# A change to a kernel

A Trainium2 kernel in raw Bass. Each change is traced through the code before it is run; then its result is given, and at the end why.

## The inputs

From the reference program:

~~~python
kernel_name = 'mk_xattn_ffn_d2_seqx_r2_418c9f'
~~~

The reference program's inputs, by name, type and shape:

~~~text
x: float32 [8, 100, 512]
ctx_1024: float32 [8, 722, 512]
L0_xattn_q_w: float32 [512, 512]
L0_xattn_q_b: float32 [512]
L0_xattn_k_w: float32 [512, 512]
L0_xattn_k_b: float32 [512]
L0_xattn_v_w: float32 [512, 512]
L0_xattn_v_b: float32 [512]
L0_xattn_o_w: float32 [512, 512]
L0_xattn_o_b: float32 [512]
L0_ffn_gamma: float32 [512]
L0_ffn_beta: float32 [512]
L0_ffn_Wg: float32 [8, 512]
L0_ffn_bg: float32 [8]
L0_ffn_W1: float32 [8, 2048, 512]
L0_ffn_b1: float32 [8, 2048]
L0_ffn_W2: float32 [8, 512, 2048]
L0_ffn_b2: float32 [8, 512]
L1_xattn_ln_g: float32 [512]
L1_xattn_ln_b: float32 [512]
L1_xattn_Wq: float32 [512, 1024]
L1_xattn_Wkv: float32 [512, 2048]
L1_xattn_Wm: float32 [512, 1024]
L1_xattn_Wo: float32 [1024, 512]
L1_xattn_bo: float32 [512]
L1_ffn_w_router: float32 [8, 512]
L1_ffn_w_gate: float32 [8, 1024, 512]
L1_ffn_w_up: float32 [8, 1024, 512]
L1_ffn_w_down: float32 [8, 512, 1024]
L1_ffn_ln_gamma: float32 [512]
L1_ffn_ln_beta: float32 [512]
~~~

## The kernel

This version passes the check below. Parts that the changes do not touch are left out, as marked.

~~~python
from contextlib import ExitStack
import numpy as np
import concourse.bass as bass
from concourse import mybir
F32 = mybir.dt.float32
F32R = mybir.dt.float32r
I32 = mybir.dt.int32
U32 = mybir.dt.uint32
ALU = mybir.AluOpType
ACT = mybir.ActivationFunctionType
AX = mybir.AxisListType.X
B, T, D, S = 8, 100, 512, 722
# ... lines 13 to 20 left out
H1, HD1 = 16, 64
INNER = H1 * HD1
IC = INNER // 128
KEYS = T + S
MB = [(T + 128 * i, min(128, KEYS - T - 128 * i)) for i in range(-(-S // 128))]
KB1 = [(0, T)] + MB
EPS = 1e-5
NEG = -1.0e30
class Steps:
    def __init__(self, eng, sem, first=0):
        self.eng, self.sem, self.first, self.n = eng, sem, first, 0
# ... lines 32 to 34 left out
    def settle(self):
        self.eng.wait_ge(self.sem, self.first + self.n)
# ... lines 37 to 42 left out
        self.ps = ctx.enter_context(nc.psum_tensor("banks", [128, 8, 512], F32))
        self.x = self.sb(ctx, "x_res", [T, B, D])
        self.ident = self.sb(ctx, "ident", [128, 128])
# ... lines 46 to 56 left out
    def sb(self, ctx, name, shape, dt=F32):
        return ctx.enter_context(self.nc.sbuf_tensor(name, shape, dt))
    def sem(self, name):
        self.sems.append(self.nc.alloc_semaphore(name=name))
        return self.sems[-1]
# ... lines 62 to 65 left out
def after(eng, sem, n):
    if type(n) is not int or n > 0:
        eng.wait_ge(sem, n)
def bc(ap, n):
    return ap.unsqueeze(len(ap.shape)).broadcast_to(list(ap.shape) + [n])
def aggregate(k, own, st, mv, rs, var_ready, some=range(B)):
# ... lines 72 to 84 left out
class RouteTiles:
# ... lines 86 to 111 left out
    def best_two(self, nc, own, b, logits, chosen):
# ... lines 113 to 123 left out
        nc.vector.tensor_scalar(self.neg[:], self.k.best[:, 0, b:b + 1], -1.0, None, ALU.mult).then_inc(chosen, 1)
    def exponentials(self, nc, act, b, chosen, raised, all_experts):
# ... lines 126 to 128 left out
        nc.scalar.activation(self.second[:], self.k.best[:, 1, b:b + 1], ACT.Exp, bias=self.neg[:]).then_inc(raised, 1)
    def weights(self, nc, dve, own, b, raised, all_experts, first, second, weighed):
# ... lines 131 to 136 left out
        nc.vector.tensor_tensor(second, first, self.second[:], ALU.mult).then_inc(weighed, 1)
# ... lines 138 to 171 left out
def front(k, ahead0):
    nc, a, ps = k.nc, k.a, k.ps
# ... lines 174 to 176 left out
    with ExitStack() as c:
# ... lines 178 to 192 left out
        kT = [k.sb(c, f"a0_kT{u}", [128, DC, 2 * T]) for u in range(2)]
        v = [k.sb(c, f"a0_v{u}", [T, D]) for u in range(2)]
        P = k.sb(c, "a0_P", [T, H0, T])
        PT = k.sb(c, "a0_PT", [T, H0, T])
        rec = k.sb(c, "a0_rec", [128, DC, T])
        y = k.sb(c, "a0_y", [128, DC, T])
        y_hi, y_lo = (k.sb(c, f"a0_y_{part}", [128, DC, T], F32R) for part in ("hi", "lo"))
        nmax = [k.sb(c, f"a0_nm{u}", [T, H0]) for u in range(2)]
# ... lines 201 to 225 left out
        pj, pjs = k.sem("a0_projected"), k.sem("a0_qk_ready")
# ... lines 227 to 249 left out
        with nc.Block() as block:
            @block.sync
            def _(sp):
# ... lines 253 to 299 left out
                for q in range(ahead0.LOADED):
# ... lines 301 to 305 left out
                    else:
                        x_out_of(range(4))
                        sp.wait_ge(pj, first_half(PAIRS - 1, "k") + 2)
                    sp.dma_start(ahead0.raw[q][:], a[ahead0.names[q][0]][ahead0.names[q][1]]).then_inc(raw_in[q], 16)
# ... lines 310 to 319 left out
            def _(pool):
                pool.memset(k.ident[:], 0.0).then_inc(made, 1)
# ... lines 322 to 338 left out
                def route_root(b):
                    pool.wait_ge(rva, b + 1)
                    pool.tensor_tensor(rrs[:, b, :], rrs[:, b, :], k.nhalf[:, 0:2], ALU.pow).then_inc(rstd, 1)
# ... lines 342 to 375 left out
            def _(pe):
# ... lines 377 to 388 left out
                def project_half(g, which, half):
# ... lines 390 to 402 left out
                    mm.then_inc(pj, 1)
# ... lines 404 to 423 left out
                def values(b):
# ... lines 425 to 430 left out
                    split_product(4, (ch[g % 2], cl[g % 2]), slice(T * i, T * i + T), wv).then_inc(vd, 1)
                def output(b):
# ... lines 433 to 436 left out
                    split_product(5, (y_hi, y_lo), slice(0, T), wo).then_inc(od, 1)
# ... lines 438 to 539 left out
            def _(dve):
# ... lines 541 to 546 left out
                def normalise_rows(b):
# ... lines 548 to 550 left out
                    nc.vector.tensor_scalar(xn[b % 2][:], k.x[:, b, :], mv[:, b, 0:1], rs[:, b:b + 1],
                                            ALU.subtract, ALU.mult).then_inc(xnr, 1)
                def projected(g, which, half):
                    if g == 0 and which == "q":
                        dve.wait_ge(qkb_in, 32)
                    dst, bias = (qT, qb) if which == "q" else (kT, kb)
                    if g >= 2:
                        dve.wait_ge(s, 2 * g - 2)
                    dve.wait_ge(pj, first_half(g, which) + half + 1)
                    m = slice(2 * half, 2 * half + 2)
                    nc.vector.tensor_tensor(dst[g % 2][:, m, :],
                                            ps[:, 6 + half, 0:4 * T].rearrange("p (m t) -> p m t", m=2),
                                            bc(bias[:, m], 2 * T), ALU.add).then_inc(pjs, 1)
# ... lines 564 to 571 left out
                def highest(b):
# ... lines 573 to 579 left out
                    nc.vector.tensor_scalar(nms[b % 2][:], nmax[b % 2][:], HD0 ** -0.5, None, ALU.mult).then_inc(nm, 1)
                def scaled(b):
# ... lines 582 to 584 left out
                    nc.vector.tensor_tensor(y[:].rearrange("p c t -> p (c t)"), ps[:, 4, 0:DC * T],
                                            rec[:].rearrange("p c t -> p (c t)"), ALU.mult).then_inc(yn, 1)
                    dve.wait_ge(yh, b + 1)
                    nc.vector.tensor_tensor(y_lo[:], y[:], y_hi[:].bitcast(F32), ALU.subtract).then_inc(yl, 1)
# ... lines 589 to 601 left out
                def route_rows(b):
                    dve.wait_ge(rstd, b + 1)
                    xb = k.x[:, b, :]
                    nc.vector.tensor_scalar(rows[:, b, 0:D], xb, rmv[:, b, 0:1], rrs[:, b, 0:1],
                                            ALU.subtract, ALU.mult).then_inc(rn, 1)
# ... lines 607 to 635 left out
                nc.vector.tensor_tensor(wgb[:], wg[:], bc(bet[:], E), ALU.mult).then_inc(wgs, 1)
# ... lines 637 to 695 left out
            def _(act):
                def turned_x(b, bank):
                    act.wait_ge(xt, b + 1)
                    i = b % 2
                    if b // 2 >= 2:
                        act.wait_ge(pj, first_half(b // 2 - 2, "q") + 2)
                    nc.scalar.copy(xT[b // 2 % 2][:, :, T * i:T * i + T],
                                   ps[:, bank, 0:DC * T].rearrange("p (c t) -> p c t", c=DC)).then_inc(xts, 1)
                def context_high(g):
# ... lines 705 to 707 left out
                    nc.scalar.copy(ch[g % 2][:], ctxT[g % 2][:]).then_inc(chd, 1)
                def weights_high(part, name):
                    act.wait_ge(w_in[name], 16)
                    nc.scalar.copy(part[0][:], w[name][:]).then_inc(whd, 1)
                def exponents(b):
                    act.wait_ge(nm, b + 1)
                    for q in range(4):
                        for f in range(4):
                            h = 4 * q + f
                            ins = nc.scalar.activation(P[:, h, :], ps[0:T, q, T * f:T * f + T], ACT.Exp,
                                                       bias=nms[b % 2][:, h:h + 1], scale=HD0 ** -0.5)
                        ins.then_inc(e, 1)
                def values(b):
                    act.wait_ge(vd, b + 1)
                    nc.scalar.copy(v[b % 2][:], ps[0:T, 4, :]).then_inc(vs, 1)
# ... lines 723 to 727 left out
                def attended_high(b):
                    act.wait_ge(yn, b + 1)
                    nc.scalar.copy(y_hi[:], y[:]).then_inc(yh, 1)
                def route_turned(b):
                    act.wait_ge(rt, b + 1)
                    nc.scalar.copy(rxT[:].rearrange("p c t -> p (c t)"), ps[:, 0, 0:DC * T]).then_inc(rx, 1)
                def rows_copied(b):
# ... lines 735 to 737 left out
                    nc.scalar.copy(rows2[:, b % COPIES, 0:D], rows[:, b, 0:D]).then_inc(copied, 1)
                def route_raised(b):
                    r.exponentials(nc, act, b, sel_r, raised, True)
                def expert_weights_high(i):
# ... lines 742 to 746 left out
                    nc.scalar.copy(ahead0.hi[i], ahead0.raw[i][:]).then_inc(e_hi, 1)
                act.wait_ge(made_more, 3)
                nc.scalar.copy(ident_r[:], k.ident[0:T, 0:T]).then_inc(rounded, 1)
                nc.scalar.copy(mask_r[:], mask[:].unsqueeze(1).broadcast_to([T, 4, T])).then_inc(rounded, 1)
# ... lines 751 to 779 left out
def experts(k, layer, first, s1=None):
    nc, a, ps = k.nc, k.a, k.ps
# ... lines 782 to 784 left out
    NB = 4 * FG
# ... lines 786 to 792 left out
    with ExitStack() as c:
# ... lines 794 to 797 left out
        raw, hi, lo = first.raw, parts("hi", first.hi), parts("lo", first.lo)
# ... lines 799 to 835 left out
        with nc.Block() as block:
            @block.sync
            def _(sp):
# ... lines 839 to 852 left out
                def load(j, e, chunks):
                    for g, i in chunks:
# ... lines 855 to 857 left out
                        sp.dma_start(raw[q % RAW][:], src.rearrange("o p c f -> (o p) c f")).then_inc(w_in[q], 16)
# ... lines 859 to 871 left out
                with sp.Fori(0, n) as j:
                    e = expert(j)
                    load(j, e, [(g, i) for g in range(1, FG) for i in range(CH) if (g, i) not in LATE])
                    if not gated:
                        sp.wait_ge(y_b, j * 2 + 1)
                        sp.dma_start(b2[:], a["b2"][bass.ds(e, 1), :].broadcast_to([128, D])).then_inc(b2_in, 16)
                    rows(j + 1)
                    load(j + 1, expert(j + 1), FIRST + LATE)
                if s1 is not None:
                    for n in range(s1.AHEAD):
                        sp.dma_start(s1.ahead(n), s1.chunk(a, n)).then_inc(ahead, 16)
                    sp.dma_start(s1.gam[:], a["ln_g"]).then_inc(ahead, 16)
                    sp.dma_start(s1.bet[:], a["ln_b"]).then_inc(ahead, 16)
# ... lines 885 to 976 left out
            def _(dve):
# ... lines 978 to 1007 left out
                def rows_low(j):
                    dve.wait_ge(xh_done, j + 1)
                    nc.vector.tensor_tensor(xl[:], xf[:], xh[:].bitcast(F32), ALU.subtract).then_inc(xl_done, 1)
# ... lines 1011 to 1018 left out
                with dve.Fori(0, n) as j:
                    for kb in range(NB):
                        dve.wait_ge(out_done, NB * j + USED + kb - 3)
                        if gated:
                            dve.wait_ge(a_done, NB * j + kb + 1 + 2)
                            nc.vector.tensor_tensor(hf[kb % 4][:], gt[kb % 2][:], ps[:, 2 + kb % 2, 0:CAP],
                                                    ALU.mult).then_inc(f_done, 1)
# ... lines 1026 to 1028 left out
                        nc.vector.tensor_tensor(hl[kb % 4][:], hf[kb % 4][:], hh[kb % 4][:].bitcast(F32),
                                                ALU.subtract).then_inc(h_done, 1)
# ... lines 1031 to 1039 left out
                    nc.vector.tensor_scalar(y[:, 0, :], ps[:, 4, :], label[:, 0, 1:2], None, ALU.mult).then_inc(y_v, 1)
                    dve.wait_ge(y_v, j + 2)
                    if not gated:
                        dve.wait_ge(b2_in, j * 16 + 16)
                        for s in range(2):
                            if s == 1:
                                dve.wait_ge(y_a, j + 2)
                            nc.vector.scalar_tensor_tensor(out=y[:, s, :], in0=b2[:], scalar=label[:, s, 1:2],
                                                           in1=y[:, s, :], op0=ALU.mult, op1=ALU.add).then_inc(y_b, 1)
# ... lines 1049 to 1053 left out
            def _(act):
# ... lines 1055 to 1063 left out
                def high(j, g, i):
# ... lines 1065 to 1067 left out
                    nc.scalar.copy(hi[g % 2][i], raw[q % RAW][:]).then_inc(hi_done, 1)
# ... lines 1069 to 1078 left out
                def rows_high(j):
# ... lines 1080 to 1082 left out
                    nc.scalar.copy(xh[:], xf[:]).then_inc(xh_done, 1)
                def labelled(j):
                    act.wait_ge(t_done, j + 2)
                    nc.scalar.copy(weight1[:], xs[:, 1, D + 1:W]).then_inc(label_a, 1)
# ... lines 1087 to 1095 left out
                with act.Fori(0, n) as j:
                    e = 0 if gated else act.value_load(k.table[0:1, bass.ds(j, 1)], min_val=0, max_val=E - 1)
                    for kb in range(NB):
# ... lines 1099 to 1103 left out
                        else:
                            nc.scalar.activation(hf[kb % 4][:], ps[:, kb % 4, 0:CAP], ACT.Gelu,
                                                 bias=b1[:, bass.ds(e * NB + kb, 1)]).then_inc(f_done, 1)
# ... lines 1107 to 1119 left out
def finish(k):
    nc, a = k.nc, k.a
    with ExitStack() as c:
# ... lines 1123 to 1133 left out
        with nc.Block() as block:
# ... lines 1135 to 1155 left out
            def _(dve):
                own = Steps(dve, own_v)
                def shift(b):
                    dve.wait_ge(ri, b + 1)
                    nc.vector.scalar_tensor_tensor(out=nm[:, b:b + 1], in0=mv[:, b, 0:1], scalar=-1.0, in1=rs[:, b:b + 1],
                                                   op0=ALU.mult, op1=ALU.mult).then_inc(ng, 1)
                def scale(b):
                    dve.wait_ge(un, b + 1)
                    nc.vector.tensor_tensor(u[b % 3][:], u[b % 3][:], lg[:], ALU.mult).then_inc(us, 1)
# ... lines 1165 to 1190 left out
class Attention1:
    AHEAD = 2
    def __init__(self, k, ctx):
        nc = k.nc
        self.q = nc.dram_tensor("own_q", (B, 128, IC, T), F32, kind="Internal").ap()
        self.kk = nc.dram_tensor("own_k", (B, 128, IC, T), F32, kind="Internal").ap()
# ... lines 1197 to 1206 left out
    def chunk(a, n):
        w, first = [(a["Wq"], 0), (a["Wkv"], 0), (a["Wkv"], INNER), (a["Wm"], 0)][n // 2]
        first += 512 * (n % 2)
        return w[:, first:first + 512].rearrange("(c p) n -> p c n", p=128)
def project(k, s1):
    nc, a, ps = k.nc, k.a, k.ps
    N = 4 * T
    with ExitStack() as c:
        CHUNKS = 8
        later = [k.sb(c, f"p_raw{n}", [128, DC, 512]) for n in range(4)]
        raw = [s1.ahead(n) if n < s1.AHEAD else later[n % 4][:] for n in range(CHUNKS)]
        hi = [k.sb(c, f"p_hi{u}", [128, DC, 512], F32R) for u in range(2)]
        lo = [k.sb(c, f"p_lo{u}", [128, DC, 512], F32R) for u in range(2)]
# ... lines 1220 to 1235 left out
        pj, st_a, st_v = k.sem("p_projected"), k.sem("p_staged_act"), k.sem("p_staged_dve")
# ... lines 1237 to 1242 left out
        with nc.Block() as block:
            @block.sync
            def _(sp):
# ... lines 1246 to 1248 left out
                for n in range(s1.AHEAD, CHUNKS):
                    if n >= s1.AHEAD + 4:
                        sp.wait_ge(lo_done, n - 3)
                    sp.dma_start(raw[n], s1.chunk(a, n)).then_inc(w_in[n], 16)
                for cc in range(2):
                    sp.dma_start(s1.craw[cc][:], a["ctxT"][0, 128 * cc:128 * cc + 128, :]).then_inc(ctx_in, 16)
                sp.wait_ge(ctx_in, 32)
            @block.gpsimd
            def _(pool):
# ... lines 1258 to 1269 left out
                for n in range(2):
                    for b in range(B):
                        u = b % 2
                        pool.wait_ge(v_st[u], 4 * n + b // 2 + 1)
                        pool.dma_start(s1.v[b][:, 512 * n:512 * n + 512], vst[u][:]).then_inc(v_out[u], 16)
# ... lines 1275 to 1277 left out
            def _(pe):
                pe.sem_inc(pj, 8)
# ... lines 1280 to 1290 left out
                for t in range(2):
                    for i in range(2):
                        pe.wait_ge(lo_done, 2 * t + i + 1)
                        for half in range(2):
                            if t == 0 and i == 0:
                                pe.wait_ge(xl_r, 4 * half + 4)
                            for m in range(4):
# ... lines 1298 to 1305 left out
                                mm.then_inc(pj, 1)
                                if t == 0 and job < 3:
                                    turn(5 + job)
                for n in range(2):
                    pe.wait_ge(lo_done, 4 + n + 1)
                    for b in range(B):
# ... lines 1312 to 1320 left out
                        mm.then_inc(pj, 1)
            def staged_v(eng, copy, u):
                def run(n):
                    for b in range(u, B, 2):
                        eng.wait_ge(pj, 8 + 32 + 8 * n + b + 1)
                        if 4 * n + b // 2 >= 1:
                            eng.wait_ge(v_out[u], 16 * (4 * n + b // 2))
                        copy(vst[u][:], ps[0:T, b % 4, :]).then_inc(v_st[u], 1)
                return run
            @block.vector
            def _(dve):
# ... lines 1332 to 1334 left out
                def low_of(n, dst, top):
                    dve.wait_ge(hi_done, n + 1)
                    nc.vector.tensor_tensor(dst, raw[n],
                                            top.bitcast(F32), ALU.subtract).then_inc(lo_done, 1)
# ... lines 1339 to 1350 left out
                def rows_low(b):
                    dve.wait_ge(xh_r, b + 1)
                    nc.vector.tensor_tensor(xl[:, :, T * b:T * b + T], xf[:, :, T * b:T * b + T],
                                            xh[:, :, T * b:T * b + T].bitcast(F32), ALU.subtract).then_inc(xl_r, 1)
                def rows_scaled(b):
                    dve.wait_ge(t_done, b + 1)
                    for cc in range(DC // 2, DC):
                        ins = nc.vector.tensor_scalar(xf[:, cc, T * b:T * b + T], ps[:, row_bank(b, cc), T * cc:T * cc + T],
                                                      s1.gam[:, cc:cc + 1], s1.bet[:, cc:cc + 1], ALU.mult, ALU.add)
                    ins.then_inc(xf_v, 1)
                for b in range(B):
# ... lines 1362 to 1366 left out
                    nc.vector.tensor_scalar(xn[b % 2][:], k.x[:, b, :], mv[:, b, 0:1], rs[:, b:b + 1],
                                            ALU.subtract, ALU.mult).then_inc(xn_r, 1)
# ... lines 1369 to 1375 left out
                for t in range(2):
                    for i in range(2):
                        for half in range(2):
                            dve.wait_ge(st_free, 4 * t + 2 * i + half + 1)
                            for m in (1, 3):
                                job = 8 * i + 4 * half + m
                                dve.wait_ge(pj, 16 * t + job + 8 + 1)
                                nc.vector.tensor_scalar(stage[half][:, :, m, :],
                                                        ps[:, m, 0:N].rearrange("p (b t) -> p b t", t=T),
                                                        scale[t], None, ALU.mult).then_inc(st_v, 1)
                            if half == 0:
                                if i == 0:
                                    low_of(2 * t + 1, lo[1][:], hi[1][:])
                                else:
                                    low_of(2 * t + 2, lo[0][:], hi[0][:])
                run = staged_v(dve, nc.vector.tensor_copy, 1)
                low_of(5, lo[1][:], hi[1][:])
                low_of(6, s1.wm[1][:, :, 0:512], s1.wm[0][:, :, 0:512])
                run(0)
                low_of(7, s1.wm[1][:, :, 512:1024], s1.wm[0][:, :, 512:1024])
                run(1)
            @block.scalar
            def _(act):
                act.sem_inc(st_a, 2)
                nc.scalar.copy(hi[0][:], raw[0]).then_inc(hi_done, 1)
                for b in range(B):
                    act.wait_ge(t_done, b + 1)
                    for cc in range(DC // 2):
                        ins = nc.scalar.activation(xf[:, cc, T * b:T * b + T], ps[:, row_bank(b, cc), T * cc:T * cc + T],
                                                   ACT.Identity, bias=s1.bet[:, cc:cc + 1], scale=s1.gam[:, cc:cc + 1])
# ... lines 1406 to 1408 left out
                    nc.scalar.copy(xh[:, :, T * b:T * b + T], xf[:, :, T * b:T * b + T]).then_inc(xh_r, 1)
                def high(n, dst):
                    if n >= s1.AHEAD:
                        act.wait_ge(w_in[n], 16)
                    nc.scalar.copy(dst, raw[n]).then_inc(hi_done, 1)
                for t in range(2):
                    for i in range(2):
                        for half in range(2):
                            act.wait_ge(st_free, 4 * t + 2 * i + half + 1)
                            for m in (0, 2):
                                job = 8 * i + 4 * half + m
                                act.wait_ge(pj, 16 * t + job + 8 + 1)
                                nc.scalar.activation(stage[half][:, :, m, :], ps[:, m, 0:N].rearrange("p (b t) -> p b t", t=T),
                                                     ACT.Identity, scale=scale[t]).then_inc(st_a, 1)
                            if half == 0:
                                if i == 0:
                                    act.wait_ge(pj, 16 * t + 8)
                                    high(2 * t + 1, hi[1][:])
                                else:
                                    act.wait_ge(pj, 16 * t + 16)
                                    high(2 * t + 2, hi[0][:])
                run = staged_v(act, nc.scalar.copy, 0)
                act.wait_ge(pj, 8 + 32)
                high(5, hi[1][:])
                high(6, s1.wm[0][:, :, 0:512])
                run(0)
                high(7, s1.wm[0][:, :, 512:1024])
                run(1)
class FirstWeights:
    LOADED = 3
    def __init__(self, k, ctx, layer, parts=None):
        L = f"e{layer}_"
        self.names = [("w1", 0), ("wout0", 0), ("w1", 1)] if layer == 0 else [("wgate", 0), ("wup", 0), ("wout1", 0)]
        self.raw = [k.sb(ctx, f"{L}raw{q}", [128, 4, 512]) for q in range(4 if layer == 0 else 3)]
        if parts is None:
            parts = [[k.sb(ctx, f"{L}{p}0_{i}", [128, 4, 512], F32R)[:] for i in range(2)] for p in ("hi", "lo")]
        self.hi, self.lo = parts
        self.xs = k.sb(ctx, f"e{layer}_xs", [128, 2, W]) if layer == 0 else None
def attend(k, s1, ahead1):
# ... lines 1448 to 1454 stand in the diff
    LOAD_AT = {0: (0, 1), 1: (2,), 2: (3,)}
    with ExitStack() as c:
# ... lines 1457 to 1466 stand in the diff
        nmax = k.sb(c, "a1_nmax", [T, H1])
        sums = k.sb(c, "a1_sums", [T, H1])
        rinv = k.sb(c, "a1_rinv", [T, H1])
        wg = k.sb(c, "r1_wg", [128, DC, E])
        mv = k.sb(c, "r1_mv", [T, B, 2])
        rs = k.sb(c, "r1_rs", [T, B])
        rows = [k.sb(c, f"r1_rows{u}", [T, W]) for u in range(2)]
        rows2 = craw[DC - 1][0:T, 0:W]
        rxT = k.sb(c, "r1_xT", [128, DC, T])
        ones = k.sb(c, "r1_ones", [T, T])
# ... lines 1477 to 1485 stand in the diff
        pt_a, pt_v = k.sem("a1_probT0_act"), k.sem("a1_probT1_dve")
        yd, ys = k.sem("a1_y"), k.sem("a1_yT_ready")
        o_in = k.sem("a1_o_in")
        od, os_, own_v = k.sem("a1_o"), k.sem("a1_added"), k.sem("a1_dve_own")
        w_in = k.sem("r1_w_in")
# ... lines 1491 to 1500 left out
        def two_banks(n):
            return ps[:, n:n + 2, :].rearrange("p a n -> p (a n)")
        def over_steps(eng, step):
            for b in range(B):
                for m in range(IC):
                    step(b, b % 2, m)
        def exists(p):
            return type(p) is not int or 0 <= p < PAIRS
        def later(b):
            return type(b) is not int or b < B - 1
        with nc.Block() as block:
            @block.sync
            def _(sp):
                def context(b, cc):
                    after(sp, cl_done, DC * (b - 1) + cc + 1)
                    if cc == DC - 1:
# ... lines 1517 to 1541 stand in the diff
                def step(b, u, m):
# ... lines 1543 to 1549 stand in the diff
                sp.wait_ge(raw_in[ahead1.LOADED - 1], 16)
            @block.gpsimd
            def _(pool):
                pool.memset(ones[:], 1.0).then_inc(made, 1)
                r.constants(pool, made)
# ... lines 1555 to 1563 stand in the diff
                    for j in range(2):
                        pool.indirect_dma_start(out=k.rows[1][:, :],
# ... lines 1566 to 1571 stand in the diff
            @block.tensor
            def _(pe):
                def memory(p, b, u, m, half, first=False):
                    if half == 0:
                        after(pe, k_a, p)
# ... lines 1577 to 1582 stand in the diff
                            pe.wait_ge(cl_done, DC * b + cc + 1)
                        cut = slice(128 * m, 128 * m + 128)
                        for t, (w, x) in enumerate(((s1.wm[0], ch[u]), (s1.wm[0], cl[u]), (s1.wm[1], ch[u]))):
                            mm = nc.tensor.matmul(ps[:, 6 + half, 0:wide], w[:, cc, cut], x[:, cc, start:start + wide],
                                                  start=cc == 0 and t == 0, stop=cc == DC - 1 and t == 2)
                    mm.then_inc(pj, 1)
                def memory_ahead(b, u, m, half):
                    if exists(IC * b + m + 2):
                        if m + 2 < IC:
                            memory(IC * b + m + 2, b, u, m + 2, half)
                        else:
                            memory(IC * b + m + 2, b + 1, 1 - u, m + 2 - IC, half)
                def turn_values(p, m):
                    pe.wait_ge(k_a, p + 1)
                    pe.wait_ge(k_v, p + 1)
                    if exists(p - 2):
                        pe.wait_ge(pt_v, p - 1)
                    else:
# ... lines 1601 to 1619 stand in the diff
                    if two == 0:
                        after(pe, v_done, p + 2 if exists(p + 1) else p + 1)
                    else:
# ... lines 1623 to 1636 stand in the diff
                        pe.wait_ge(ys, p)
                    for n, (first, size) in enumerate(KB1):
                        for two in range(2):
                            mm = nc.tensor.matmul(ps[HD1 * two:HD1 * two + HD1, 6, 384:384 + T],
                                                  v[s][0:size, n, HD1 * two:HD1 * two + HD1],
                                                  PT[two][0:size, n, :],
                                                  start=n == 0, stop=n == len(KB1) - 1)
                    mm.then_inc(yd, 1)
# ... lines 1645 to 1650 stand in the diff
                    for j in range(IC):
                        mm = nc.tensor.matmul(ps[0:T, 7, :], yT[:, j, :], s1.wo[:, j, :],
                                              start=j == 0, stop=j == IC - 1)
                    mm.then_inc(od, 1)
                def route_turn(b):
                    pe.wait_ge(rn, b + 1)
                    keys_copied(b + 1, TURN_AT)
                    for cc in range(DC):
                        mm = nc.tensor.transpose(ps[:, 7, T * cc:T * cc + T], rows[b % 2][:, 128 * cc:128 * cc + 128],
                                                 k.ident[0:T, 0:T])
# ... lines 1661 to 1670 left out
                def route_rank(b):
# ... lines 1672 to 1674 left out
                    keys_copied(b + 1, RANK_AT)
                    nc.tensor.matmul(ps[0:T, 7, 0:E], r.upper[:], r.sel[:], start=True, stop=True)
                    nc.tensor.matmul(ps[0:T, 7, E:2 * E], ones[:], r.sel[:], start=True, stop=True).then_inc(rk, 1)
                def back(b, m):
                    return (b, m - 1) if m >= 1 else (b - 1, IC - 1)
                def step(b, u, m):
                    p = IC * b + m
                    scores(p, b, m)
                    prev = exists(p - 1)
                    if prev:
                        turn(p - 1, back(b, m)[1], 0)
                    memory_ahead(b, u, m, 0)
                    if prev:
                        turn(p - 1, back(b, m)[1], 1)
                    if m == OUTPUT_AT + 1:
                        after(pe, os_, b)
                    if m == TURN_AT + 1:
                        after(pe, rx, b)
                    if m == LOGITS_AT + 1:
                        after(pe, lgc, b)
                    if m == (RANK_AT + 1) % IC:
                        after(pe, rkc, b - 1)
                    memory_ahead(b, u, m, 1)
                    if exists(p + 1):
                        turn_values(p + 1, (m + 1) % IC)
                    if m == OUTPUT_AT and b >= 1:
                        output(b - 1)
                    if prev:
                        attended(p - 1, *back(b, m))
                    if m == TURN_AT and b >= 1:
                        route_turn(b - 1)
                    if m == LOGITS_AT and b >= 1:
                        route_logits(b - 1)
                    if m == RANK_AT and b >= 1:
                        route_rank(b - 1)
# ... lines 1710 to 1715 left out
                over_steps(pe, step)
                for two in range(2):
                    turn(PAIRS - 1, IC - 1, two)
                attended(PAIRS - 1, B - 1, IC - 1)
# ... lines 1720 to 1724 left out
            def _(dve):
                def split(b, u, cc):
                    dve.wait_ge(ch_done, DC * b + cc + 1)
                    nc.vector.tensor_tensor(cl[u][:, cc, :], craw[cc][:], ch[u][:, cc, :].bitcast(F32), ALU.subtract)\
                        .then_inc(cl_done, 1)
# ... lines 1730 to 1737 stand in the diff
                    nc.vector.tensor_reduce(nmax[:, h:h + 1], two_banks(2 * two)[0:T, 0:KEYS], AX, ALU.max, negate=True)\
                        .then_inc(nm, 1)
                def normalise(p, m, two):
                    h = 2 * m + two
# ... lines 1742 to 1748 stand in the diff
                    to = PT[1]
                    nc.vector.tensor_copy(to[:, 0:5, :].rearrange("p n t -> p (n t)"), ps[:, 4, 0:5 * T])
                    nc.vector.tensor_copy(to[:, 5:7, :].rearrange("p n t -> p (n t)"), ps[:, 5, 0:2 * T])\
                        .then_inc(pt_v, 1)
                def add_output(b):
# ... lines 1754 to 1765 left out
                def route_rows(b):
                    dve.wait_ge(rstd, b + 1)
                    after(dve, scattered[b % 2], 16 * (b // 2))
                    nc.vector.tensor_scalar(rows[b % 2][:, 0:D], k.x[:, b, :], mv[:, b, 0:1], rs[:, b:b + 1],
                                            ALU.subtract, ALU.mult).then_inc(rn, 1)
# ... lines 1771 to 1778 left out
                def route_weights(b):
                    after(dve, scattered2, 16 * b)
# ... lines 1781 to 1784 left out
                def expert_weights_low(i):
                    dve.wait_ge(e_hi, i + 1)
                    nc.vector.tensor_tensor(ahead1.lo[i], ahead1.raw[i][:], ahead1.hi[i].bitcast(F32), ALU.subtract)
                def step(b, u, m):
                    p = IC * b + m
                    highest(p, m, 0)
                    highest(p, m, 1)
                    normalise(p, m, 0)
                    if exists(p - 1):
                        turned(p - 1, (m - 1) % IC)
# ... lines 1795 to 1800 stand in the diff
                        add_output(b - 1)
                    if m == STATS_AT and b >= 1:
                        route_stats(b - 1)
                    if m == ROWS_AT and b >= 1:
                        route_rows(b - 1)
                    if m == LOGITS_AT and b >= 1:
                        route_best(b - 1)
                    if m == RANK_AT and b >= 1:
                        route_slot(b - 1)
                        route_weights(b - 1)
                for cc in range(DC):
# ... lines 1812 to 1817 stand in the diff
                for i in range(len(ahead1.lo)):
                    expert_weights_low(i)
                add_output(B - 1)
                route_stats(B - 1)
                route_rows(B - 1)
# ... lines 1823 to 1826 left out
            @block.scalar
            def _(act):
                def split(b, u, cc):
                    act.wait_ge(craw_in[cc], 16 * b + 16)
                    nc.scalar.copy(ch[u][:, cc, :], craw[cc][:]).then_inc(ch_done, 1)
# ... lines 1832 to 1842 stand in the diff
                    to = PT[0]
                    nc.scalar.copy(to[:, 0:5, :].rearrange("p n t -> p (n t)"), ps[:, 4, 0:5 * T])
# ... lines 1845 to 1851 stand in the diff
                    act.wait_ge(yd, p + 1)
                    nc.scalar.copy(yT[:, m, :], ps[:, 6, 384:384 + T]).then_inc(ys, 1)
                def route_turned(b):
                    act.wait_ge(rt, b + 1)
                    nc.scalar.copy(rxT[:].rearrange("p c t -> p (c t)"), ps[:, 7, 0:DC * T]).then_inc(rx, 1)
                def rows_copied(b):
                    act.wait_ge(rn, b + 1)
                    after(act, scattered2, 16 * b)
                    act.wait_ge(cl_done, DC * min(b + 3, B))
                    nc.scalar.copy(rows2[:, 0:D], rows[b % 2][:, 0:D]).then_inc(copied, 1)
                def route_raised(b):
                    r.exponentials(nc, act, b, sel_r, raised, False)
                def expert_weights_high(i):
                    act.wait_ge(raw_in[i], 16)
                    act.wait_ge(pj, 2 * PAIRS)
                    nc.scalar.copy(ahead1.hi[i], ahead1.raw[i][:]).then_inc(e_hi, 1)
                def step(b, u, m):
                    p = IC * b + m
                    if exists(p - 1):
                        turned(p - 1, (m - 1) % IC)
                    exponent(p, m, 0)
                    exponent(p, m, 1)
                    if exists(p + 2):
                        keys(p + 2, (m + 2) % IC)
                    if exists(p + 1):
                        values(p + 1, (m + 1) % IC)
                    if exists(p - 1):
                        attended(p - 1, (m - 1) % IC)
                    if m == TURN_AT and b >= 1:
                        route_turned(b - 1)
                    if b == B - 1 and m == IC - 2:
                        expert_weights_high(0)
                    if m in SPLIT_AT and later(b):
                        split(b + 1, 1 - u, SPLIT_AT[m])
                    if m == COPY_AT and b >= 1:
                        rows_copied(b - 1)
                        route_raised(b - 1)
                for cc in range(DC):
                    split(0, 0, cc)
                for m in range(2):
                    keys(m, m)
                values(0, 0)
                over_steps(act, step)
                turned(PAIRS - 1, IC - 1)
                attended(PAIRS - 1, IC - 1)
                expert_weights_high(1)
                rows_copied(B - 1)
                route_turned(B - 1)
                route_raised(B - 1)
def build(nc, a):
    with ExitStack() as ctx:
        k = Core(nc, ctx, a)
        with ExitStack() as shared:
            s1 = Attention1(k, shared)
            with ExitStack() as c:
                first = FirstWeights(k, c, 0)
                front(k, first)
                k.end_stage()
                experts(k, 0, first, s1)
                k.end_stage()
            s1.context_weights(k, shared)
            project(k, s1)
            k.end_stage()
            first = FirstWeights(k, shared, 1, [[w[:, :, 512 * i:512 * i + 512] for i in range(2)] for w in s1.wm])
            attend(k, s1, first)
            k.end_stage()
            experts(k, 1, first)
# ... lines 1919 to 1953 left out
~~~

## The check

Each version is built for the chip and then run in the instruction-level simulator with its race detector on. The run must end, and the outputs must be finite and agree with the reference within bounds. A version can fail by a data race, a semaphore race, a deadlock, NaN or inf, wrong values, a read of memory that it has not written, or a refusal by the build. The simulator fills memory that was never written with NaN and refuses most reads of bytes that still belong to an earlier tile.

## Change 1, to the kernel above

~~~diff
--- before.py
+++ after.py
@@ -1448,7 +1448,8 @@
     nc, a, ps = k.nc, k.a, k.ps
     HALF = [(0, 362), (362, S - 362)]
     WIDE = [(0, 512), (512, KEYS - 512)]
-    SLOTS = 4
+    QK_SLOTS, V_SLOTS, P_SLOTS = 2, 3, 3
+    MEMORY = 2 * T
     PAIRS = B * IC
     OUTPUT_AT, STATS_AT, ROWS_AT, TURN_AT, LOGITS_AT, COPY_AT, RANK_AT = 1, 2, 3, 4, 5, 6, 7
     SPLIT_AT = {2 + cc: cc for cc in range(DC)}
@@ -1457,10 +1458,12 @@
         craw = s1.craw + [k.sb(c, f"a1_craw{u}", [128, S]) for u in range(2, DC)]
         ch = [k.sb(c, f"a1_ch{u}", [128, DC, S], F32R) for u in range(2)]
         cl = [k.sb(c, f"a1_cl{u}", [128, DC, S], F32R) for u in range(2)]
-        q = [k.sb(c, f"a1_q{u}", [128, T]) for u in range(SLOTS)]
-        kT = [k.sb(c, f"a1_kT{u}", [128, KEYS]) for u in range(SLOTS)]
-        v = [k.sb(c, f"a1_v{u}", [128, len(KB1), 128]) for u in range(SLOTS)]
-        P = [k.sb(c, f"a1_P{u}", [T, KEYS]) for u in range(4)]
+        own_qk = [k.sb(c, f"a1_own{u}", [128, 2, T]) for u in range(QK_SLOTS)]
+        qk_hi = [k.sb(c, f"a1_qk_hi{u}", [128, T + KEYS], F32R) for u in range(QK_SLOTS)]
+        qk_lo = [k.sb(c, f"a1_qk_lo{u}", [128, T + KEYS], F32R) for u in range(QK_SLOTS)]
+        mem = [k.sb(c, f"a1_mem{u}", [128, S]) for u in range(QK_SLOTS)]
+        v = [k.sb(c, f"a1_v{u}", [128, len(KB1), 128]) for u in range(V_SLOTS)]
+        P = [k.sb(c, f"a1_P{u}", [T, KEYS]) for u in range(P_SLOTS)]
         PT = [k.sb(c, f"a1_PT{u}", [128, len(KB1), T]) for u in range(2)]
         yT = k.sb(c, "a1_yT", [128, IC, T])
         bo = k.sb(c, "a1_bo", [T, D])
@@ -1477,9 +1480,11 @@
         r = RouteTiles(k, c, "r1_")
         craw_in = [k.sem(f"a1_craw_in{cc}") for cc in range(DC)]
         ch_done, cl_done = k.sem("a1_ch_done"), k.sem("a1_cl_done")
-        qk_in = [k.sem(f"a1_qk_in{s}") for s in range(SLOTS)]
-        v_in = [k.sem(f"a1_v_in{s}") for s in range(SLOTS)]
+        qk_in = [k.sem(f"a1_qk_in{s}") for s in range(QK_SLOTS)]
+        v_in = [k.sem(f"a1_v_in{s}") for s in range(V_SLOTS)]
+        own_hi, own_lo = k.sem("a1_own_hi_ready"), k.sem("a1_own_lo_ready")
         pj, k_a, k_v = k.sem("a1_projected"), k.sem("a1_keys_act"), k.sem("a1_keys_dve")
+        k_h, k_l = k.sem("a1_keys_hi_ready"), k.sem("a1_keys_lo_ready")
         vt, v_done = k.sem("a1_values_turned"), k.sem("a1_values_copied")
         sc, nm, ex = k.sem("a1_scores"), k.sem("a1_max"), k.sem("a1_exp")
         ri, pn, pt = k.sem("a1_rinv"), k.sem("a1_prob"), k.sem("a1_prob_turned")
@@ -1517,25 +1522,26 @@
                         after(sp, scattered2, 16 * (b - 2))
                     sp.dma_start(craw[cc][:], a["ctxT"][bass.ds(b, 1), 128 * cc:128 * cc + 128, :]
                                  .rearrange("b p s -> p (b s)")).then_inc(craw_in[cc], 16)
-                def own(b, m):
-                    b, m = b + m // IC, m % IC
-                    p, s = IC * b + m, m % SLOTS
+                def own_queries_keys(p):
                     if not exists(p):
                         return
-                    after(sp, sc, p - SLOTS + 1)
-                    sp.dma_start(q[s][:], s1.q[bass.ds(b, 1), :, m, :].rearrange("b p t -> p (b t)"))\
-                        .then_inc(qk_in[s], 16)
-                    sp.dma_start(kT[s][:, 0:T], s1.kk[bass.ds(b, 1), :, m, :].rearrange("b p t -> p (b t)"))\
-                        .then_inc(qk_in[s], 16)
-                    after(sp, yd, p - SLOTS + 1)
-                    sp.dma_start(v[s][0:T, 0, :], s1.v[bass.ds(b, 1), :, 128 * m:128 * m + 128]
-                                 .rearrange("b t n -> t (b n)")).then_inc(v_in[s], 16)
+                    b, m, s = p // IC, p % IC, p % QK_SLOTS
+                    after(sp, own_lo, p - QK_SLOTS + 1)
+                    sp.dma_start(own_qk[s][:, 0, :], s1.q[b, :, m, :]).then_inc(qk_in[s], 16)
+                    sp.dma_start(own_qk[s][:, 1, :], s1.kk[b, :, m, :]).then_inc(qk_in[s], 16)
+                def own_values(p):
+                    if not exists(p):
+                        return
+                    b, m, s = p // IC, p % IC, p % V_SLOTS
+                    after(sp, yd, p - V_SLOTS + 1)
+                    sp.dma_start(v[s][0:T, 0, :], s1.v[b, :, 128 * m:128 * m + 128]).then_inc(v_in[s], 16)
                 for cc in range(2):
                     sp.sem_inc(craw_in[cc], 16)
                 for cc in range(2, DC):
                     context(0, cc)
-                for m in range(SLOTS - 1):
-                    own(0, m)
+                for p in range(2):
+                    own_queries_keys(p)
+                    own_values(p)
                 sp.dma_start(s1.wo[:], a["Wo"].rearrange("(c p) n -> p c n", p=128)).then_inc(o_in, 16)
                 sp.dma_start(bo[:], a["bo"].partition_broadcast(T)).then_inc(o_in, 16)
                 sp.dma_start(wg[:], a["Wg1"].rearrange("(c p) e -> p c e", p=128)).then_inc(w_in, 16)
@@ -1543,7 +1549,8 @@
                     if m in LOAD_AT and later(b):
                         for cc in LOAD_AT[m]:
                             context(b + 1, cc)
-                    own(b, m + SLOTS - 1)
+                    own_queries_keys(IC * b + m + 2)
+                    own_values(IC * b + m + 2)
                     if b == B - 1 and m < ahead1.LOADED:
                         sp.dma_start(ahead1.raw[m][:], a[ahead1.names[m][0]][ahead1.names[m][1]]).then_inc(raw_in[m], 16)
                 over_steps(sp, step)
@@ -1555,9 +1562,19 @@
                 pool.wait_ge(made, 1 + r.CONSTANTS)
                 pool.affine_select(out=r.upper[:], in_=ones[:], compare_op=ALU.is_gt, fill=0.0,
                                    base=0, pattern=[[1, T]], channel_multiplier=-1).then_inc(made_more, 1)
-                for b in range(B):
+                def own_split(p):
+                    s = p % QK_SLOTS
+                    raw = own_qk[s][:].rearrange("p a t -> p (a t)")
+                    pool.wait_ge(qk_in[s], 32 * (p // QK_SLOTS + 1))
+                    after(pool, sc, p - QK_SLOTS + 1)
+                    pool.tensor_copy(qk_hi[s][:, 0:MEMORY], raw).then_inc(own_hi, 1)
+                    pool.wait_ge(own_hi, p + 1)
+                    pool.tensor_tensor(qk_lo[s][:, 0:MEMORY], raw, qk_hi[s][:, 0:MEMORY].bitcast(F32), ALU.subtract)\
+                        .then_inc(own_lo, 1)
+                def route_root(b):
                     pool.wait_ge(va, b + 1)
                     pool.tensor_tensor(rs[:, b:b + 1], rs[:, b:b + 1], k.nhalf[:, 0:1], ALU.pow).then_inc(rstd, 1)
+                def route_store(b):
                     pool.wait_ge(slotted, b + 1)
                     pool.wait_ge(weighed, b + 1)
                     pool.wait_ge(copied, b + 1)
@@ -1566,6 +1583,19 @@
                                                 out_offset=bass.IndirectOffsetOnAxis(ap=k.slot[:, j, b:b + 1], axis=0),
                                                 in_=rows2 if j else rows[b % 2][:], in_offset=None)\
                             .then_inc(scattered2 if j else scattered[b % 2], 16)
+                def step(b, u, m):
+                    p = IC * b + m
+                    if exists(p + 2):
+                        own_split(p + 2)
+                    if m == STATS_AT and b >= 1:
+                        route_root(b - 1)
+                    if m == RANK_AT and b >= 1:
+                        route_store(b - 1)
+                for p in range(2):
+                    own_split(p)
+                over_steps(pool, step)
+                route_root(B - 1)
+                route_store(B - 1)
                 pool.wait_ge(scattered2, 16 * B)
                 for u in range(2):
                     pool.wait_ge(scattered[u], 8 * B)
@@ -1577,6 +1607,7 @@
                         after(pe, ys, p - 3)
                     else:
                         after(pe, k_v, p)
+                        after(pe, k_h, p)
                     start, wide = HALF[half]
                     for cc in range(DC):
                         if m == 0 and half == 0:
@@ -1601,19 +1632,19 @@
                         after(pe, v_done, p)
                     for nb, (first, size) in enumerate(MB):
                         mm = nc.tensor.transpose(ps[0:size, 4 + nb // 4, 128 * (nb % 4):128 * (nb % 4) + 128],
-                                                 kT[m % SLOTS][:, first:first + size], k.ident[:])
+                                                 mem[p % QK_SLOTS][:, first - T:first - T + size], k.ident[:])
                     mm.then_inc(vt, 1)
                 def scores(p, b, m):
-                    s = m % SLOTS
-                    pe.wait_ge(qk_in[s], 32 * (2 * b + m // SLOTS + 1))
-                    pe.wait_ge(k_a, p + 1)
-                    pe.wait_ge(k_v, p + 1)
+                    hi, lo = qk_hi[p % QK_SLOTS], qk_lo[p % QK_SLOTS]
+                    pe.wait_ge(own_lo, p + 1)
+                    pe.wait_ge(k_l, p + 1)
                     after(pe, ex, 2 * p)
                     for f, (first, wide) in enumerate(WIDE):
-                        for two in range(2):
-                            r = slice(HD1 * two, HD1 * two + HD1)
-                            mm = nc.tensor.matmul(ps[0:T, 2 * two + f, 0:wide], q[s][r, :],
-                                                  kT[s][r, first:first + wide], start=True, stop=True)
+                        for t, (x, y) in enumerate(((hi, hi), (hi, lo), (lo, hi))):
+                            for two in range(2):
+                                r = slice(HD1 * two, HD1 * two + HD1)
+                                mm = nc.tensor.matmul(ps[0:T, 2 * two + f, 0:wide], x[r, 0:T],
+                                                      y[r, T + first:T + first + wide], start=t == 0, stop=t == 2)
                     mm.then_inc(sc, 1)
                 def turn(p, m, two):
                     pe.wait_ge(pn, 2 * p + two + 1)
@@ -1623,14 +1654,14 @@
                         pe.wait_ge(pt_a, p + 1)
                     for n, (first, size) in enumerate(KB1):
                         mm = nc.tensor.transpose(ps[0:size, 4 + n // 5, T * (n % 5):T * (n % 5) + T],
-                                                 P[(2 * m + two) % 4][:, first:first + size], k.ident[0:T, 0:T])
+                                                 P[(2 * p + two) % P_SLOTS][:, first:first + size], k.ident[0:T, 0:T])
                     mm.then_inc(pt, 1)
                 def attended(p, b, m):
-                    s = m % SLOTS
+                    s = p % V_SLOTS
                     pe.wait_ge(pt_a, p + 1)
                     pe.wait_ge(pt_v, p + 1)
                     pe.wait_ge(v_done, p + 1)
-                    pe.wait_ge(v_in[s], 16 * (2 * b + m // SLOTS + 1))
+                    pe.wait_ge(v_in[s], 16 * (p // V_SLOTS + 1))
                     if exists(p + 3):
                         pe.wait_ge(k_a, p + 4)
                     else:
@@ -1645,6 +1676,7 @@
                 def keys_copied(b, m):
                     if exists(IC * b + m + 2):
                         pe.wait_ge(k_v, IC * b + m + 3)
+                        pe.wait_ge(k_h, IC * b + m + 3)
                 def output(b):
                     pe.wait_ge(ys, IC * (b + 1))
                     keys_copied(b + 1, OUTPUT_AT)
@@ -1730,8 +1762,15 @@
                 def keys(p, m):
                     dve.wait_ge(pj, 2 * p + 2)
                     start, wide = HALF[1]
-                    nc.vector.tensor_copy(kT[m % SLOTS][:, T + start:T + start + wide], ps[:, 7, 0:wide])\
+                    nc.vector.tensor_copy(mem[p % QK_SLOTS][:, start:start + wide], ps[:, 7, 0:wide])\
                         .then_inc(k_v, 1)
+                def keys_low(p):
+                    s = p % QK_SLOTS
+                    dve.wait_ge(k_v, p + 1)
+                    dve.wait_ge(k_a, p + 1)
+                    dve.wait_ge(k_h, p + 1)
+                    nc.vector.tensor_tensor(qk_lo[s][:, MEMORY:], mem[s][:], qk_hi[s][:, MEMORY:].bitcast(F32),
+                                            ALU.subtract).then_inc(k_l, 1)
                 def highest(p, m, two):
                     h = 2 * m + two
                     dve.wait_ge(sc, p + 1)
@@ -1742,7 +1781,8 @@
                     dve.wait_ge(ex, 2 * p + two + 1)
                     nc.vector.reciprocal(rinv[:, h:h + 1], sums[:, h:h + 1]).then_inc(ri, 1)
                     dve.wait_ge(ri, 2 * p + two + 1)
-                    nc.vector.tensor_scalar(P[h % 4][:], P[h % 4][:], rinv[:, h:h + 1], None, ALU.mult)\
+                    to = P[(2 * p + two) % P_SLOTS]
+                    nc.vector.tensor_scalar(to[:], to[:], rinv[:, h:h + 1], None, ALU.mult)\
                         .then_inc(pn, 1)
                 def turned(p, m):
                     dve.wait_ge(pt, 2 * p + 2)
@@ -1795,6 +1835,7 @@
                     normalise(p, m, 1)
                     if exists(p + 2):
                         keys(p + 2, (m + 2) % IC)
+                        keys_low(p + 2)
                     if m in SPLIT_AT and later(b):
                         split(b + 1, 1 - u, SPLIT_AT[m])
                     if m == OUTPUT_AT and b >= 1:
@@ -1812,6 +1853,7 @@
                     split(0, 0, cc)
                 for m in range(2):
                     keys(m, m)
+                    keys_low(m)
                 dve.wait_ge(made, 1 + r.CONSTANTS)
                 over_steps(dve, step)
                 turned(PAIRS - 1, IC - 1)
@@ -1832,11 +1874,16 @@
                 def keys(p, m):
                     act.wait_ge(pj, 2 * p + 1)
                     start, wide = HALF[0]
-                    nc.scalar.copy(kT[m % SLOTS][:, T + start:T + start + wide], ps[:, 6, 0:wide]).then_inc(k_a, 1)
+                    hi = qk_hi[p % QK_SLOTS]
+                    nc.scalar.copy(hi[:, MEMORY + start:MEMORY + start + wide], ps[:, 6, 0:wide])
+                    nc.scalar.copy(mem[p % QK_SLOTS][:, start:start + wide], ps[:, 6, 0:wide]).then_inc(k_a, 1)
+                    act.wait_ge(pj, 2 * p + 2)
+                    start, wide = HALF[1]
+                    nc.scalar.copy(hi[:, MEMORY + start:MEMORY + start + wide], ps[:, 7, 0:wide]).then_inc(k_h, 1)
                 def exponent(p, m, two):
                     h = 2 * m + two
                     act.wait_ge(nm, 2 * p + two + 1)
-                    nc.scalar.activation(P[h % 4][:], two_banks(2 * two)[0:T, 0:KEYS], ACT.Exp, bias=nmax[:, h:h + 1],
+                    nc.scalar.activation(P[(2 * p + two) % P_SLOTS][:], two_banks(2 * two)[0:T, 0:KEYS], ACT.Exp, bias=nmax[:, h:h + 1],
                                          accum_out=sums[:, h:h + 1]).then_inc(ex, 1)
                 def turned(p, m):
                     act.wait_ge(pt, 2 * p + 1)
@@ -1845,7 +1892,7 @@
                     nc.scalar.copy(to[:, 5:7, :].rearrange("p n t -> p (n t)"), ps[:, 5, 0:2 * T]).then_inc(pt_a, 1)
                 def values(p, m):
                     act.wait_ge(vt, p + 1)
-                    to = v[m % SLOTS]
+                    to = v[p % V_SLOTS]
                     nc.scalar.copy(to[:, 1:5, :].rearrange("p n d -> p (n d)"), ps[:, 4, :])
                     nc.scalar.copy(to[:, 5:7, :].rearrange("p n d -> p (n d)"), ps[:, 5, 0:256]).then_inc(v_done, 1)
                 def attended(p, m):
~~~

### Trace

1. Hunks in order.
- Constants: SLOTS=4 becomes QK_SLOTS=2, V_SLOTS=3, P_SLOTS=3, with MEMORY=200.
- Buffers: `q` and `kT` become `own_qk`, `qk_hi`, `qk_lo`, `mem`; `v` and `P` drop to three slots.
- Semaphores: `qk_in`, `v_in` are resized; `own_hi`, `own_lo`, `k_h`, `k_l` are new.
- SP: `own` is split into `own_queries_keys` and `own_values`.
- Pool: `own_split` is added; routing moves into `step`.
- PE: `memory` half 1 and `keys_copied` also wait on `k_h`; `turn_values` reads `mem`; `scores` makes three F32R products; `turn` and `attended` use new indices.
- DVE: `keys` writes `mem`; `keys_low` is new; `normalise` is reindexed.
- ACT: `keys` makes three copies from banks 6 and 7; `exponent` and `values` are reindexed.

2. Shapes. KEYS = 822, so `qk_hi` has 922 columns: 0:100 query, 100:200 own keys, 200:922 memory. The `scores` slices are `T+0:T+512` = 100:612 and 612:922, widths 512 and 310. `mem` has 722 columns; the last block of `MB` has `first` = 100+640 = 740 and size 82, giving 640:722. All are in bounds, and each score output stays within one bank.

3. Space. Old: 1600+13152+14336+13152 = 42240 bytes. New: 1600+7376+7376+5776+10752+9864 = 42744. Growth is 504 bytes. The total cannot be formed, since the tiles of lines 46-56 and others are left out. No refusal follows from the printed lines.

4. Are own queries and keys overwritten early? For p=0,1 the load has no wait. For p=2, `after(sp, own_lo, 1)` makes split 0 finish first. For p=63, `own_lo` must reach 62, so split 61, the last reader of slot 1, is finished. Pool waits `qk_in` ≥ 32·(p//2+1): 32, 32, 64, and 1024 for p=63. Both DMAs of a slot add 32, and the next pair is issued only after that wait was met, so no partial completion count can be borrowed.

5. Does Pool overwrite halves still read by PE? `own_split(2)` waits `sc` ≥ 1, hence scores 0 are finished; p=63 waits `sc` ≥ 62. The second Pool instruction waits `own_hi` ≥ p+1 before reading `qk_hi`. Both operate on SBUF, partition for partition, so the PSUM prohibition for Pool is not touched.

6. Memory halves. ACT issues `keys(p+2)` after both `exponent(p, ...)`, which wait for `nm` and so for `sc` ≥ p+1. For p=0, `keys(2)` overwrites slot 0 after scores 0. Scores 0 followed `turn_values(0)` on PE, and matmuls complete in order. They also waited `k_l` ≥ 1, so `keys_low(0)` has read `mem[0]`. DVE overwrites after `normalise(0, ...)`, which waits `ex`, also after `sc`. The middle and last trips have the same distance of two. `keys_low` waits for `k_v`, `k_a` and `k_h`, closing the source writes.

7. P over three slots. Head n uses n%3. At p=1, head 2 uses slot 2 and head 3 uses slot 0. Head 3 needs `turn(0,0)` complete; ACT's `turned(0)` already waited `pt` ≥ 1. At p=20, heads 40 and 41 need heads 37 and 38 turned; `turned(19)` waited `pt` ≥ 39, covering both. At p=63, heads 126 and 127 need 123 and 124; the wait is 125. `turn` and `normalise` use the same formula.

8. V over three slots. `own_values(3)` waits `yd` ≥ 1, after attended 0. ACT `values(3)` is issued in step 2, after ACT's `attended(0)` in step 1 waited `yd` ≥ 1. At p=63 `own_values` waits `yd` ≥ 61, so attended 60, same slot 0, is finished. `v_in` for p=63 waits 16·22 = 352, the 22 loads of slot 0.

9. Can the stronger waits deadlock? In step p, ACT `keys(p+2)` now needs PE's half 1. PE reaches it after `turn(p-1,1)`, whose `pt_a` comes from ACT's `turned(p-1)` at the start of step p. The half also waits `k_v` and `k_h` ≥ p+2, made in step p-1. DVE then waits for the ACT keys, whose `nm` predecessors DVE already made. Pool may stop in `route_store` at m=7, but its `own_split(p+2)` precedes that, so PE can enter step p+1 without it. The printed part shows no cycle; PE prologue lines 1710-1715 are left out.

10. PE banks. `scores` uses banks 0,2 for f=0 and 1,3 for f=1. The three products of each bank start at t=0 and stop at t=2; the interleaved group lies in another bank. Row halves 0:64 and 64:128 therefore never share a bank. `start` does not clear another open group's bits.

11. Bank 6. ACT reads it twice in `keys`, then increments `k_a`. The attended matmul into 384:484 waits `k_a` ≥ p+4, so it follows both copies. Memory half 0 also waits `k_a`. No other engine reads bank 6 in `keys`, so this remains separated.

12. Bank 7 is different. DVE has:
`dve.wait_ge(pj, 2 * p + 2)` and `tensor_copy(mem..., ps[:, 7, 0:wide])`.
ACT now has:
`act.wait_ge(pj, 2 * p + 2)` and `scalar.copy(hi..., ps[:, 7, 0:wide])`.
Is either ordered after the other? For p=0 both need only `pj` ≥ 2. DVE does not wait `k_h` before this read, only later in `keys_low`; ACT waits neither `k_v` nor `k_l`. The two reads cover columns 0:360 of all 128 partitions. ACT first does two bank-6 copies, but that is duration, not an order.

13. Is there an order through earlier work on a later trip? For p=20 both copies belong to step 18. DVE has finished issuing `normalise(18,1)` and `turned(17)`; ACT has issued `exponent(18,1)`. Those order both after scores 18, but the only common release of bank 7 is `pj` ≥ 42. For p=63 it is `pj` ≥ 128 on both. No edge joins the copies. `memory` and `keys_copied` wait for both afterwards and protect only against PE's next write.

14. Do two reads matter? The Trainium skill's "PSUM — Partial Sum Buffer" states that ScalarE and VectorE may not access one bank and quadrant simultaneously, reads against reads included; the result is a collision error and wrong read data. The old code had ACT on bank 6 and DVE on bank 7. The new third ACT copy removes that separation in all four quadrants.

15. Remaining places. Routing Pool work keeps its order: root at m=2 before DVE needs `rstd` at m=3, store at m=7, and the tail handles B-1. `rows2` reuse still follows `scattered2`. The new SBUF tensor subtractions have both inputs at partition 0, so the quadrant warning is not met.

16. Weighing: slot reuse, semaphore counts and progress close on printed waits. The unordered ACT and DVE reads of bank 7 occur for all 64 pairs, starting in the prologue. The forecast is a PSUM bank conflict. The remaining doubt is whether the checker treats read against read as the chip does, plus the space total that cannot be formed.

Verdict before the run: it fails with a data race (chance of passing: 40 in 100).

### Result

The version failed with a data race.

~~~text
PsumBankConflict: PSUM bank conflict (core 0): Activation READ(banks) and the earlier DVE READ(banks) both use PSUM bank 7, partitions 0-31, and nothing orders them: the earlier instruction is DVE instruction #866 and engine Activation is only synchronized with DVE instructions through #865.
Prior Instruction I-11812 : DVE TensorCopy wait:S[a1_projected]>=2 out=[dt.float32@a1_mem0_set+362:[[722, 128], [1, 360]]] in=[dt.float32@banks_set+3584:[[4096, 128], [1, 360]]]  update:S[a1_keys_dve]++1
Current Instruction I-13717 : ACT TensorCopy wait:S[a1_projected]>=2 out=[dt.float32r@a1_qk_hi0_set+562:[[922, 128], [1, 360]]] in=[dt.float32@banks_set+3584:[[4096, 128], [1, 360]]]  update:S[a1_keys_hi_ready]++1
~~~

## Why change 1 failed

Another version passed the same check. Against the failing version:

~~~diff
--- before.py
+++ after.py
@@ -1607,7 +1607,6 @@
                         after(pe, ys, p - 3)
                     else:
                         after(pe, k_v, p)
-                        after(pe, k_h, p)
                     start, wide = HALF[half]
                     for cc in range(DC):
                         if m == 0 and half == 0:
@@ -1676,7 +1675,6 @@
                 def keys_copied(b, m):
                     if exists(IC * b + m + 2):
                         pe.wait_ge(k_v, IC * b + m + 3)
-                        pe.wait_ge(k_h, IC * b + m + 3)
                 def output(b):
                     pe.wait_ge(ys, IC * (b + 1))
                     keys_copied(b + 1, OUTPUT_AT)
@@ -1877,9 +1875,12 @@
                     hi = qk_hi[p % QK_SLOTS]
                     nc.scalar.copy(hi[:, MEMORY + start:MEMORY + start + wide], ps[:, 6, 0:wide])
                     nc.scalar.copy(mem[p % QK_SLOTS][:, start:start + wide], ps[:, 6, 0:wide]).then_inc(k_a, 1)
-                    act.wait_ge(pj, 2 * p + 2)
+                def keys_second(p):
+                    s = p % QK_SLOTS
+                    act.wait_ge(k_v, p + 1)
                     start, wide = HALF[1]
-                    nc.scalar.copy(hi[:, MEMORY + start:MEMORY + start + wide], ps[:, 7, 0:wide]).then_inc(k_h, 1)
+                    nc.scalar.copy(qk_hi[s][:, MEMORY + start:MEMORY + start + wide], mem[s][:, start:start + wide])\
+                        .then_inc(k_h, 1)
                 def exponent(p, m, two):
                     h = 2 * m + two
                     act.wait_ge(nm, 2 * p + two + 1)
@@ -1922,6 +1923,8 @@
                         keys(p + 2, (m + 2) % IC)
                     if exists(p + 1):
                         values(p + 1, (m + 1) % IC)
+                    if exists(p + 2):
+                        keys_second(p + 2)
                     if exists(p - 1):
                         attended(p - 1, (m - 1) % IC)
                     if m == TURN_AT and b >= 1:
@@ -1937,6 +1940,7 @@
                     split(0, 0, cc)
                 for m in range(2):
                     keys(m, m)
+                    keys_second(m)
                 values(0, 0)
                 over_steps(act, step)
                 turned(PAIRS - 1, IC - 1)
~~~

The change gave bank 7 a second reader in `keys`. DVE runs `nc.vector.tensor_copy(mem[p % QK_SLOTS][:, start:start + wide], ps[:, 7, 0:wide])`. ACT now also runs `nc.scalar.copy(hi[:, MEMORY + start:MEMORY + start + wide], ps[:, 7, 0:wide])`. Both wait only for `pj` ≥ 2p+2. For p=0 that is the printed `a1_projected>=2` on I-11812 and I-13717.

The offsets agree: 7·512 = 3584, 200+362 = 562 in `a1_qk_hi0`, and 360 columns each. The message says ACT is synchronized with DVE only through #865, while the copy is #866. `keys_low` waits for `k_h` later, which orders nothing between the copies. In the passing kernel, ACT's `keys` read only bank 6 and DVE's only bank 7.

The repair moves ACT's copy into `keys_second`, which waits `k_v` ≥ p+1 and reads `mem[s]`, an SBUF copy of the same values. Only DVE then reads bank 7 for the memory keys. It is called in the prologue and in `step`, before `keys_low` needs `k_h`. This cures the conflict.

The deciding rule is in the message and in the Trainium skill's "PSUM — Partial Sum Buffer": two engines on one bank and quadrant collide, reads against reads included. When the copies overlap, a chip raises `PSUM_COLLISION` and reads return wrong data. No chip run is shown.

The trace in hindsight. Step 12 decided it, with step 14 supplying the rule; steps 13 and 16 rightly placed the fault in the prologue as well as on later trips. Recounted: 42240 and 42744 bytes, 504 of growth; `pj` 42 and 128 for p=20 and 63; 22 loads giving 352; head 38 covered by `pt` ≥ 39.

Step 6's "Scores 0 followed `turn_values(0)` on PE" rests on left-out PE prologue lines, and step 9 names the same gap.

The result settles step 16's doubt: the checker does object to read against read. The space doubt is settled too, since the version was built and simulated. No second fault was named.

To carry over. When a change makes ScalarE read a PSUM bank that VectorE also reads, look for what orders one of the two reads after the other, directly or through another engine; a shared wait on the matmul orders neither, and reads of one bank and quadrant that nothing orders can collide.
